# A change to a kernel

A Trainium2 kernel in raw Bass. Each change is traced through the code before it is run; then its result is given, and at the end why.

## The inputs

The reference program's inputs, by name, type and shape:

~~~text
x: float32 [8, 256, 256]
ctx_2048: float32 [8, 64, 256]
itok_Sx4_0_63: int32 [256, 4]
L0_xattn_desc_router: float32 [64, 256]
L0_xattn_W_q: float32 [256, 256]
L0_xattn_b_q: float32 [256]
L0_ffn_router_w: float32 [16, 256]
L0_ffn_e_bias: float32 [16]
L0_ffn_gate_up_proj: float32 [16, 192, 256]
L0_ffn_down_proj: float32 [16, 256, 96]
L0_ffn_shared_gate_w: float32 [96, 256]
L0_ffn_shared_up_w: float32 [96, 256]
L0_ffn_shared_down_w: float32 [256, 96]
L1_xattn_context_lens: int32 [1]
L1_xattn_Wq: float32 [256, 256]
L1_xattn_bq: float32 [256]
L1_xattn_gq: float32 [256]
L1_xattn_Wk: float32 [256, 256]
L1_xattn_bk: float32 [256]
L1_xattn_gk: float32 [256]
L1_xattn_Wv: float32 [256, 256]
L1_xattn_bv: float32 [256]
L1_xattn_Wk_img: float32 [256, 256]
L1_xattn_bk_img: float32 [256]
L1_xattn_gk_img: float32 [256]
L1_xattn_Wv_img: float32 [256, 256]
L1_xattn_bv_img: float32 [256]
L1_xattn_Wo: float32 [256, 256]
L1_xattn_bo: float32 [256]
L1_ffn_w_gate: float32 [8, 256]
L1_ffn_w1: float32 [8, 704, 256]
L1_ffn_w2: float32 [8, 256, 704]
L1_ffn_w3: float32 [8, 704, 256]
~~~

## The kernel

This version passes the check below. Parts that the changes do not touch are left out, as marked.

~~~python
import math
from contextlib import ExitStack
import numpy as np
import concourse.bass as bass
from concourse import mybir
F32 = mybir.dt.float32
BF16 = mybir.dt.bfloat16
F32R = mybir.dt.float32r
I32 = mybir.dt.int32
ALU = mybir.AluOpType
ACT = mybir.ActivationFunctionType
AX = mybir.AxisListType
P = 128
B, S, D = 8, 256, 256
KD = D // P
NT = B * S // P
TB = S // P
NK = 64
TOPK_SETS = 4
E0, I0 = 16, 96
C0 = E0 * I0 // P + 1
E1, I1 = 8, 704
C1 = -(-I1 // P)
# ... lines 24 to 29 left out
HALF1 = I1 // 2
W13 = 2 * I1
WE = KD * W13 + C1 * D
TOP1 = 2
NBLK = (TOP1 * NT * P - E1) // P + E1
NSRC = TOP1 * NT
# ... lines 36 to 41 stand in the diff
    return [float(v) for v in c.convert(kind=np.polynomial.Polynomial).coef]
def program(nc, x_in, ctx_in, ctxT_in, itok_in, descT_in, wq0_in, bq0_in, rw0_in, ebias_in,
            gu0_in, dn0_in, wq1_in, bq1_in, gq1_in, wk1_in, bk1_in, gk1_in, wv1_in, bv1_in,
            wo1_in, bo1_in, wg1_in, wexp_in, out_rows):
    with ExitStack() as st:
        def sb(name, shape, dt=F32):
# ... lines 48 to 54 stand in the diff
            with ExitStack() as scope:
                found, at = [], 0
                for name, first, columns in places:
                    if first > at:
                        scope.enter_context(nc.sbuf_tensor(f"before_{name}", [P, first - at], F32))
# ... lines 60 to 73 stand in the diff
            names = "abcd"[:len(shape)]
            if len(shape) > 1:
                v = v.rearrange(f"p ({' '.join(names)}) -> p {' '.join(names)}",
                                **dict(zip(names[:-1], shape)))
# ... lines 78 to 83 stand in the diff
        kvar = view(wexp, 4096, B * NK // P)
        krst = view(wexp, 4100, B * NK // P)
        kdiag = view(wexp, 4608, B * NK // P, P)
        bv_row = wexp[0:1, 5120:5120 + D]
        ms = view(wexp, 5632, NT, NK)
        picked = view(wexp, 6656, NT, NK)
        ex = view(wexp, 7680, NT, NK)
        wT = wexp[0:NK, 8704:8704 + NT * P]
        ctx_sb = wexp[0:NK, 10752:10752 + B * D].rearrange("p (b d) -> p b d", b=B)
        wq0 = view(wexp, 12800, KD, D)
        descT = view(wexp, 13312, KD, NK)
        route0 = view(wexp, 13440, KD, NK)
        negmask = view(wexp, 13568, TB, NK)
        hit = view(wexp, 13696, TB, NK)
        brow = wexp[0:1, 13824:13824 + NK]
        gu0 = view(wexp, late, KD, GU0)
        gu_high = view(gu_high_mem, 0, KD, GU0)
        gu_low = view(gu_low_mem, 0, KD, GU0)
        dn0 = view(wexp, late + KD * GU0, C0, D)
        dn_high = view(dn_high_mem, 0, C0, D)
        dn_low = view(dn_low_mem, 0, C0, D)
# ... lines 105 to 110 stand in the diff
        h_low = view(h_low_mem, 0, 2, 512)
        last = 7 * WE
        kbd = view(wexp, last, 2, KD * HALF)
        pT = view(wexp, last + 2048, 2, 8, P)
        bo_rows = view(wexp, last + 4096, D)
        xn = view(arena, 0, 2, TB, D)
        xn2 = view(arena, 2560, 2, TB, D)
        xn3 = view(arena, 2048, 2, TB, D)
        xn_of, bank_of = (xn, xn, xn2, xn3), (None, None, 5, 7)
        cT = arena[0:96, 0:1024].bitcast(BF16)
        c3 = arena[:, 1024:1792].bitcast(BF16).rearrange("p (t c) -> p t c", t=NT)
        spread = arena[0:96, 1792:2560].bitcast(BF16)
        sc0 = view(arena, 2560, NT, E0)
        sel0 = view(arena, 2816, NT, E0 + 4)
        rep0 = view(arena, 3136, NT, E0 + 4)
        cw0 = view(arena, 3456, NT, E0)
        res0 = view(arena, 3712, NT, E0)
        shift = view(arena, 0, H * NK)
        probs = view(arena, 1024, H * NK)
        sqT = view(arena, 1024, 2, KD, S)
        qt = view(arena, 3072, 2, KD, P)
        attT = view(arena, 3584, KD * P)
        rec1 = view(arena, 3840, P)
        attU = view(wexp, last + 1024, KD * P)
        srep1 = view(arena, 4096, P)
        filler = view(arena, 1024, D)
        li = view(arena, 1024, NT, E1)
        sh = view(arena, 1152, NT, E1)
        key = view(arena, 1280, NT, E1)
        zz = view(arena, 1408, NT, E1)
        po = view(arena, 1536, NT, E1)
# ... lines 142 to 153 stand in the diff
        ident = sb("ident", [P, P])
        identb = sb("identb", [P, P], BF16)
        ones = sb("ones", [P, P])
        st6 = sb("st6", [P, TB, 6])
        mv = sb("mv", [P, TB, 2])
# ... lines 159 to 170 left out
        bq0 = sb("bq0", [P, KD])
        rw0 = sb("rw0", [P, KD, E0])
        ebias = sb("ebias", [P, E0])
        wq1 = sb("wq1", [P, KD, D])
        wo1 = sb("wo1", [P, KD, D])
# ... lines 176 to 182 stand in the diff
        hmask = sb("hmask", [P, H // 2])
        gmask = sb("gmask", [P, H // 4])
        pmask = sb("pmask", [P, 2])
        mx1 = sb("mx1", [P, H])
        ssq = sb("ssq", [P, NT])
        rq = sb("rq", [P, NT])
        nmr = sb("nmr", [P, NT])
        small8 = sb("small8", [P, 3, E1])
# ... lines 191 to 199 left out
        slot_w = sb("slot_w", [P, NBLK])
        slot_row = sb("slot_row", [P, NBLK], I32)
        blkno = sb("blkno", [P, COLS])
        blk = sb("blk", [P, NBLK])
        blk_i = sb("blk_i", [P, NBLK], I32)
        m1 = sb("m1", [P, NT])
        ps = st.enter_context(nc.psum_tensor("ps", [P, 8 * 512], F32))
        def bank(i, n=1):
            return ps[:, 512 * i:512 * (i + n)]
        a_bias, a_exp, a_masked, a_max = sem("a_bias"), sem("a_exp"), sem("a_masked"), sem("a_max")
        a_mixed, a_picked, a_rec, a_route = sem("a_mixed"), sem("a_picked"), sem("a_rec"), sem("a_route")
        a_routed, a_scored, a_top, a_turned = sem("a_routed"), sem("a_scored"), sem("a_top"), sem("a_turned")
        a_wT, a_wts = sem("a_wT"), sem("a_wts")
        b_c3, b_cT, b_down, b_hidden = sem("b_c3"), sem("b_cT"), sem("b_down"), sem("b_hidden")
        b_high, b_low, b_max, b_mult = sem("b_high"), sem("b_low"), sem("b_max"), sem("b_mult")
        b_prod, b_routed, b_sig, b_silu = sem("b_prod"), sem("b_routed"), sem("b_sig"), sem("b_silu")
        b_spread, b_step, b_turned, b_up = sem("b_spread"), sem("b_step"), sem("b_turned"), sem("b_up")
        blk_ready, counted, fill_done, gg_ready = sem("blk_ready"), sem("counted"), sem("fill_done"), sem("gg_ready")
        g_mask = sem("g_mask")
        kept, res_done, rest_done, slots_known = sem("kept"), sem("res_done"), sem("rest_done"), sem("slots_known")
        w_high, w_low, xn_stored = sem("w_high"), sem("w_low"), sem("xn_stored")
        c_att, c_attU, c_biased, c_spread = sem("c_att"), sem("c_attU"), sem("c_biased"), sem("c_spread")
        rep_done = sem("rep_done")
        c_kbd, c_max, c_pT, c_probs = sem("c_kbd"), sem("c_max"), sem("c_pT"), sem("c_probs")
        c_proj, c_pv, c_q, c_qT = sem("c_proj"), sem("c_pv"), sem("c_q"), sem("c_qT")
        c_qt, c_rec, c_rq, c_scores = sem("c_qt"), sem("c_rec"), sem("c_rq"), sem("c_scores")
        c_shift, c_sq, c_ssq, c_turned = sem("c_shift"), sem("c_sq"), sem("c_ssq"), sem("c_turned")
        c_var = sem("c_var")
        d_added, d_columns, d_down, d_hT = sem("d_added"), sem("d_columns"), sem("d_down"), sem("d_hT")
        d_hidden, d_logits, d_max, d_onehot = sem("d_hidden"), sem("d_logits"), sem("d_max"), sem("d_onehot")
        d_placed, d_silu, d_step, d_turned = sem("d_placed"), sem("d_silu"), sem("d_step"), sem("d_turned")
        d_up, d_values, d_xt, d_xturned = sem("d_up"), sem("d_values"), sem("d_xt"), sem("d_xturned")
        d_y = sem("d_y")
        dve_const = sem("dve_const")
        in_bo, in_ctx, in_exp0, in_exp7 = sem("in_bo"), sem("in_ctx"), sem("in_exp0"), sem("in_exp7")
        in_ffn0, in_itok, in_kv, in_rest = sem("in_ffn0"), sem("in_itok"), sem("in_kv"), sem("in_rest")
        in_set0, in_x0, in_x1 = sem("in_set0"), sem("in_x0"), sem("in_x1")
        k_copied, k_diag, k_pow, k_psum = sem("k_copied"), sem("k_diag"), sem("k_pow"), sem("k_psum")
        k_scaled, k_spread, k_sum, k_var = sem("k_scaled"), sem("k_spread"), sem("k_sum"), sem("k_var")
        ln_copied, ln_mv, ln_rows, ln_rstd = sem("ln_copied"), sem("ln_mv"), sem("ln_rows"), sem("ln_rstd")
        ln_stats, ln_turned, ln_var = sem("ln_stats"), sem("ln_turned"), sem("ln_var")
        pool_fill, pool_slot, pool_step = sem("pool_fill"), sem("pool_slot"), sem("pool_step")
        s_mask, sel_done = sem("s_mask"), sem("sel_done")
# ... lines 243 to 248 stand in the diff
        NG = NT // 4
        def each(eng, n, lead, step, body):
            for i in range(lead):
                body(i, i)
            with eng.Fori(0, (n - lead) // step) as turn:
                for j in range(step):
                    body(turn * step + (lead + j), lead + j)
        block = st.enter_context(nc.Block())
        @block.sync
        def _(sp):
            x_v = x_in.rearrange("b (j p) d -> p (b j) d", p=P)
            half = 2 * TB
            rows_v = out_rows.rearrange("(t p) d -> p t d", p=P)
            sp.dma_start(x_sb[:, 0:half, :], x_v[:, 0:half, :]).then_inc(in_x0, 16)
            sp.dma_start(x_sb[:, half:NT, :], x_v[:, half:NT, :]).then_inc(in_x1, 16)
            sp.dma_start(wq0, wq0_in.rearrange("(k p) n -> p k n", p=P)).then_inc(in_set0, 16)
            sp.dma_start(descT, descT_in.rearrange("(k p) n -> p k n", p=P)).then_inc(in_set0, 16)
            sp.dma_start(bq0[:, :], bq0_in).then_inc(in_set0, 16)
            sp.dma_start(itok[:, :, :], itok_in.rearrange("(j p) k -> p j k", p=P)).then_inc(in_itok, 16)
            sp.dma_start(ctx_sb, ctx_in.rearrange("b n d -> n b d")).then_inc(in_ctx, 16)
            for k in range(KD):
                for m, src in enumerate((wk1_in, wv1_in)):
                    sp.dma_start(wkv[:, k, m, :], src[k * P:(k + 1) * P, :]).then_inc(in_kv, 16)
                for r in range(2):
                    sp.dma_start(ctxT[:, k, :, r, :], ctxT_in[k * P:(k + 1) * P, :].rearrange(
                        "p (b n) -> p b n", b=B)).then_inc(in_kv, 16)
            for m, src in enumerate((bq1_in, gq1_in, bk1_in, gk1_in)):
                sp.dma_start(vecs[:, m, :], src).then_inc(in_kv, 16)
            sp.dma_start(bv_row, bv1_in.unsqueeze(0)).then_inc(in_kv, 16)
            sp.dma_start(rw0[:, :, :], rw0_in.rearrange("(k p) n -> p k n", p=P)).then_inc(in_rest, 16)
            sp.dma_start(ebias[:, :], ebias_in.partition_broadcast(P)).then_inc(in_rest, 16)
            for k in range(KD):
                sp.dma_start(gu0[:, k, :], gu0_in[k * P:(k + 1) * P, :]).then_inc(in_ffn0, 16)
            sp.dma_start(dn0, dn0_in).then_inc(in_ffn0, 16)
            sp.dma_start(wq1[:, :, :], wq1_in.rearrange("(k p) n -> p k n", p=P)).then_inc(in_rest, 16)
            sp.dma_start(wo1[:, :, :], wo1_in.rearrange("(k p) n -> p k n", p=P)).then_inc(in_rest, 16)
            sp.dma_start(wg1[:, :, :], wg1_in.rearrange("(k p) n -> p k n", p=P)).then_inc(in_rest, 16)
            xn_v = xn_rows.rearrange("(t p) d -> p t d", p=P)
# ... lines 287 to 298 stand in the diff
                sp.dma_start(xn_v[:, 4 * q:4 * (q + 1), :], xr[:, 4 * q:4 * (q + 1), :]).then_inc(xn_stored, 16)
            sp.wait_ge(rest_done, 16)
# ... lines 301 to 306 stand in the diff
            pool.memset(ident[:, :], 0.0).then_inc(pool_step, 1)
            pool.memset(ones[:, :], 1.0).then_inc(pool_step, 1)
            pool.memset(hmask[:, :], 1.0).then_inc(pool_step, 1)
            pool.memset(mhalf[:, :], -0.5).then_inc(pool_step, 1)
            pool.iota(iota[:, :], [[1, P]], base=0, channel_multiplier=0,
# ... lines 312 to 340 left out
            def power_of(norm, b):
                pool.wait_ge(ln_var, norm * B + b + 1)
                pool.tensor_tensor(rstd[:, bass.ds(b * TB, TB)], ve[:, bass.ds(b * TB, TB)],
                                   mhalf[:, 0:1].broadcast_to([P, TB]), ALU.pow).then_inc(ln_rstd, 1)
            def power(norm):
                each(pool, B, 0, 2, lambda b, k: power_of(norm, b))
            pool.wait_ge(pool_step, 9)
            power(0)
            pool.memset(spread, 0.0).then_inc(pool_step, 1)
            v = spread.rearrange("p (e u) -> p e u", e=E0)
            for part in range(3):
                pool.wait_ge(pool_step, 10 + part)
                pool.affine_select(out=v, in_=v, compare_op=ALU.not_equal, fill=1.0, base=-32 * part,
                                   pattern=[[-1, E0], [0, I0]], channel_multiplier=1).then_inc(pool_step, 1)
            for k in range(KD):
                pool.wait_ge(w_high, k + 1)
                pool.tensor_tensor(gu_low[:, k, :], gu0[:, k, :], gu_high[:, k, :].bitcast(F32),
                                   ALU.subtract).then_inc(w_low, 1)
            pool.wait_ge(k_var, 1)
            pool.tensor_tensor(krst, kvar, mhalf[:, 0:1].broadcast_to([P, B * NK // P]), ALU.pow).then_inc(k_pow, 1)
            power(1)
            def low_rows(b):
                pool.wait_ge(b_routed, b + 1)
                pair = slice(b * S, (b + 1) * S)
                pool.tensor_tensor(xn_low[:, :, pair], xn_full[:, :, pair], xn_high[:, :, pair].bitcast(F32),
                                   ALU.subtract).then_inc(b_low, 1)
            for b in range(2):
                low_rows(b)
            pool.wait_ge(w_high, KD + 1)
# ... lines 370 to 376 stand in the diff
                for m in range(KD):
                    pool.tensor_tensor(
                        kbd[:, k % 2, m * HALF:(m + 1) * HALF].rearrange("p (h n) -> p h n", h=H // 4),
                        kT[:, m:m + 1, bass.ds(b * NK, NK)].broadcast_to([P, H // 4, NK]),
                        gmask[:, :].unsqueeze(2).broadcast_to([P, H // 4, NK]),
                        ALU.mult).then_inc(c_kbd, 1)
            pool.wait_ge(g_mask, 1)
            pool.wait_ge(x_new, XB)
# ... lines 385 to 388 left out
            def add_bias(b, k):
                pool.wait_ge(ln_rows, 2 * B + b + 1)
                o = x_sb[:, bass.ds(b * TB, TB), :]
                pool.tensor_tensor(o, o, bo_rows.unsqueeze(1).broadcast_to([P, TB, D]), ALU.add).then_inc(c_biased, 1)
            each(pool, B, 0, 2, add_bias)
# ... lines 394 to 397 left out
            power_of(3, 0)
            with pool.Fori(2, B // 2) as pair:
                for k in range(2):
                    diagonal(pair * 2 + k, 2 + k)
                    power_of(3, pair * 2 + k - 3)
            for b in range(B - 3, B):
                power_of(3, b)
# ... lines 405 to 414 left out
            def fetch(i):
                if i >= 2:
                    pool.wait_ge(d_xturned, i - 1)
                pool.indirect_dma_start(
                    out=xg[:, i % 2, :], out_offset=None, in_=xn_rows,
                    in_offset=bass.IndirectOffsetOnAxis(ap=slot_row[:, i:i + 1], axis=0)).then_inc(xg_in[i % 2], 16)
            def add_rows(i):
# ... lines 422 to 424 left out
                pool.indirect_dma_start(
                    out=out_rows, out_offset=bass.IndirectOffsetOnAxis(ap=slot_row[:, i:i + 1], axis=0),
                    in_=yb[:, i % 2, :], in_offset=None, compute_op=ALU.add).then_inc(d_added, 16)
# ... lines 428 to 434 left out
            for i in range(NBLK):
                add_rows(i)
                if i + 4 < NBLK:
                    fetch(i + 4)
        @block.scalar
        def _(act):
            def copy_batch(norm, b, k):
                act.wait_ge(ln_turned, norm * B + b + 1)
                act.activation(xnT[:, :, bass.ds(b * S, S)],
                               bank(bank_of[norm] or k % 2).rearrange("p (k n) -> p k n", k=KD),
                               ACT.Copy).then_inc(ln_copied, 1)
            def copy_rows(norm):
                each(act, B, 0, 2, lambda b, k: copy_batch(norm, b, k))
            act.wait_ge(a_route, 1)
            act.activation(route0, bank(6)[:, 0:KD * NK].rearrange("p (k n) -> p k n", k=KD),
                           ACT.Copy, scale=1.0 / math.sqrt(D)).then_inc(a_routed, 1)
            act.activation(brow, bank(6)[0:1, 256:256 + NK], ACT.Copy,
# ... lines 452 to 454 left out
            for k in range(KD):
                act.activation(gu_high[:, k, :], gu0[:, k, :], ACT.Copy).then_inc(w_high, 1)
            act.wait_ge(k_psum, 1)
            act.wait_ge(in_kv, 16 * 13)
            for m in range(KD):
                act.activation(kT[:, m, :], bank(6 + m), ACT.Identity, bias=vecs[:, 2, m:m + 1]).then_inc(k_copied, 1)
                act.activation(ksq[:, m, :], bank(6 + m), ACT.Square, bias=vecs[:, 2, m:m + 1]).then_inc(k_copied, 1)
            with act.Fori(0, B) as b:
                act.wait_ge(a_top, b * 2 + 2)
                for j in range(TB):
                    act.activation(ex[:, b * TB + j, :], ms[:, b * TB + j, :], ACT.Exp,
                                   bias=negm[:, bass.ds(b * TB + j, 1)]).then_inc(a_exp, 1)
            for q in range(NT // 4):
                act.wait_ge(a_turned, q + 1)
                act.activation(wT[:, q * 512:(q + 1) * 512], bank(4 + q % 2)[0:NK, :], ACT.Copy).then_inc(a_wT, 1)
            act.activation(dn_high, dn0, ACT.Copy).then_inc(w_high, 1)
            def copy_parts(b, k):
                act.wait_ge(ln_turned, B + b + 1)
                rows = bank(k % 2).rearrange("p (k n) -> p k n", k=KD)
                act.activation(xn_full[:, :, bass.ds(b * S, S)], rows, ACT.Copy)
                act.activation(xn_high[:, :, bass.ds(b * S, S)], rows, ACT.Copy).then_inc(ln_copied, 1)
            each(act, B, 0, 2, copy_parts)
            act.wait_ge(b_routed, B)
            act.activation(sc0, bank(3)[:, 0:NT * E0].rearrange("p (t e) -> p t e", t=NT), ACT.Sigmoid).then_inc(b_sig, 1)
            for g in range(4):
                act.wait_ge(b_turned, g + 1)
                act.activation(cT[:, g * 512:(g + 1) * 512], bank(4 + g % 2).bitcast(BF16)[0:96, 0:512],
                               ACT.Copy).then_inc(b_cT, 1)
            def silu_group(g, k):
                for c in range(C0):
                    i, rows = g * C0 + c, P if c < C0 - 1 else I0
                    act.wait_ge(b_up, i + 1)
                    if k or c >= 2:
                        act.wait_ge(b_prod, i if c == 0 else i - 1)
# ... lines 489 to 495 stand in the diff
                if k >= 2:
                    act.wait_ge(c_ssq, b - 1)
                for m in range(KD):
                    act.activation(sqT[:, k % 2, m, :], bank(2 + k % 2)[:, m * S:(m + 1) * S], ACT.Square,
                                   bias=vecs[:, 0, m:m + 1]).then_inc(c_sq, 1)
                    act.activation(xnT[:, m, bass.ds(b * S, S)], bank(2 + k % 2)[:, m * S:(m + 1) * S],
# ... lines 502 to 509 left out
            def pick_tile(t, k):
                if k >= 2:
                    act.wait_ge(c_scores, t - 1)
                act.activation(qt[:, k % 2, :, :], xnT[:, :, bass.ds(t * P, P)], ACT.Copy).then_inc(c_qt, 1)
            def exp_scores(t, k):
# ... lines 515 to 519 left out
                act.activation(probs, shift, ACT.Exp, scale=rq[:, bass.ds(t, 1)]).then_inc(c_probs, 1)
            def copy_probs(t, k):
# ... lines 522 to 524 left out
                act.activation(pT[:, k % 2, :, :], bank(2, 2).rearrange("p (c n) -> p c n", c=8),
                               ACT.Copy).then_inc(c_pT, 1)
            def copy_values(t):
# ... lines 528 to 530 left out
                act.activation(attU, bank(4)[:, 0:D], ACT.Copy).then_inc(c_attU, 1)
# ... lines 532 to 543 left out
                    copy_batch(3, t // 2 - 3, 0)
            copy_batch(3, B - 1, 1)
            act.wait_ge(d_logits, 1)
            act.wait_ge(xr_shift, 1)
            with act.Fori(0, NT) as t:
                act.activation(xr[:, t, 0:D], x_sb[:, t, :], ACT.Identity, bias=nmr[:, bass.ds(t, 1)],
# ... lines 550 to 557 stand in the diff
                    act.wait_ge(d_hidden, i)
                act.activation(sg1.rearrange("p (a n) -> p a n", a=2),
                               bank(0, 2).rearrange("p (a n) -> p a n", a=2)[:, :, 0:HALF1],
                               ACT.Silu).then_inc(d_silu, 1)
# ... lines 562 to 570 stand in the diff
        @block.tensor
        def _(pe):
            def turn_rows(norm, b, k):
                pe.wait_ge(ln_rows, norm * B + b + 1)
                if norm >= 2:
# ... lines 576 to 638 left out
            def mix(b):
                pe.wait_ge(a_wT, b // 2 + 1)
                if b >= 2:
                    pe.wait_ge(x_new, TB * (b - 1))
# ... lines 643 to 666 left out
            def in_parts(out, high, low, rows_high, rows_low, start, stop):
                pe.matmul(out, high, rows_high, start=start, stop=False, skip_group_check=True)
                pe.matmul(out, high, rows_low, start=False, stop=False, skip_group_check=True)
                return pe.matmul(out, low, rows_high, start=False, stop=stop, skip_group_check=True)
# ... lines 671 to 681 left out
            def down0(g, c, k):
                i, rows = g * C0 + c, P if c < C0 - 1 else I0
                if c == 0 and k:
                    pe.wait_ge(x_new, g * 2 + XA)
# ... lines 686 to 692 left out
            def ffn0_group(g, k):
# ... lines 694 to 696 left out
                for c in range(C0 - 1):
                    if k or c >= 1:
                        pe.wait_ge(b_mult, g * (C0 - 1) + c)
# ... lines 700 to 714 left out
            pe.wait_ge(b_cT, NG)
# ... lines 716 to 737 left out
            def queries_squares(b, k):
                queries(b, k)
                if k == 1:
                    pe.wait_ge(x_new, XB)
# ... lines 742 to 797 left out
            def project(t, k):
                pe.wait_ge(c_att, t + 1)
                if k:
                    pe.wait_ge(x_new, t + XB)
# ... lines 802 to 817 left out
            def route1(b):
                pe.wait_ge(ln_copied, 3 * B + b + 1)
                for t in range(b * TB, (b + 1) * TB):
                    for h in range(KD):
                        mm = pe.matmul(bank(0)[:, t * E1:(t + 1) * E1], xnT[:, h, t * P:(t + 1) * P], wg1[:, h, :],
                                       start=(h == 0), stop=(h == KD - 1))
                if b == B - 1:
                    mm.then_inc(d_logits, 1)
# ... lines 826 to 833 left out
            pe.matmul(bank(4)[:, 0:NT * E1], upper[:, :], keep.rearrange("p t e -> p (t e)"), start=True, stop=True)
            pe.matmul(bank(5)[:, 0:NT * E1], ones[:, :], keep.rearrange("p t e -> p (t e)"),
# ... lines 836 to 844 left out
            def turn_slots(i, k):
                pe.wait_ge(xg_in[k % 2], ((i // 2) * 16 if isinstance(i, int) else (i - k % 2) * 8) + 16)
                if k:
                    pe.wait_ge(d_xt, i)
                for h in range(KD):
                    mm = pe.transpose(bank(7)[:, h * P:(h + 1) * P], xg[:, k % 2, h * P:(h + 1) * P], ident[:, :])
                mm.then_inc(d_xturned, 1)
            def up1(i, k, expert):
# ... lines 853 to 881 stand in the diff
                return pe.value_load(at, min_val=0, max_val=(E1 - 1) * WE)
            def block_pe(i, k, more=True):
                up1(i, k, expert_of(i))
                if k:
                    down1(i - 1, k - 1, expert_of(i - 1))
                if more:
                    turn_slots(i + 1, k + 1)
                turn_hidden(i, k)
            pe.wait_ge(in_exp0, 16 * 7)
            pe.wait_ge(in_exp7, 16)
            turn_slots(0, 0)
            pe.wait_ge(blk_ready, 1)
            each(pe, NBLK - 1, 2, 2, block_pe)
            block_pe(NBLK - 1, 2, False)
            down1(NBLK - 1, 2, expert_of(NBLK - 1))
        @block.vector
        def _(dve):
            def stats(norm, b):
                dve.memset(carrier[:, :], 0.0)
                for j in range(TB):
                    dve.bn_stats(st6[:, j, :], x_sb[:, b * TB + j, :]).then_inc(ln_stats, 1)
# ... lines 903 to 907 left out
                dve.tensor_copy(mean[:, bass.ds(b * TB, TB)], mv[:, :, 0])
                dve.tensor_scalar(ve[:, bass.ds(b * TB, TB)], mv[:, :, 1], 1e-5, None,
                                  ALU.add).then_inc(ln_var, 1)
            def rows_of(norm, b, k):
# ... lines 912 to 914 left out
                for j in range(TB):
                    t = b * TB + j
                    to = xn_of[norm]
                    r = dve.tensor_scalar(to[:, k % 2, j, :], x_sb[:, t, :], mean[:, bass.ds(t, 1)],
                                          rstd[:, bass.ds(t, 1)], ALU.subtract, ALU.mult)
# ... lines 920 to 952 left out
            dve.tensor_scalar(negmask, negmask, 1.0, -NEG, ALU.subtract, ALU.mult).then_inc(s_mask, 1)
# ... lines 954 to 977 left out
            def mix_values(b, k):
                dve.wait_ge(v_psum, b + 1)
                o = vbd[:, b, :, :].rearrange("p a (r n) -> p a r n", r=2)
                half = pmask[:, :].unsqueeze(1)
                dve.tensor_tensor(o, bank(4 + k % 2)[:, 0:D].rearrange("p (a r n) -> p a r n", a=8, r=2),
                                  half.unsqueeze(3).broadcast_to([P, 8, 2, HD]), ALU.mult).then_inc(v_ready, 1)
# ... lines 984 to 993 left out
            def weigh_sets(t, k):
                dve.wait_ge(a_exp, t + 1)
                dve.wait_ge(a_picked, t + 1)
                dve.scalar_tensor_tensor(out=ms[:, t, :], in0=picked[:, t, :], scalar=1.0e38, in1=ex[:, t, :],
                                         op0=ALU.is_gt, op1=ALU.mult, accum_out=sums[:, bass.ds(t, 1)]).then_inc(a_wts, 1)
# ... lines 999 to 1012 left out
            def mix_sets(b, k):
                dve.wait_ge(a_mixed, b + 1)
                for j in range(TB):
                    t = b * TB + j
                    dve.scalar_tensor_tensor(out=x_sb[:, t, :], in0=bank(6 + k % 2)[:, j * D:(j + 1) * D],
                                             scalar=recs[:, bass.ds(t, 1)], in1=x_sb[:, t, :],
                                             op0=ALU.mult, op1=ALU.add).then_inc(x_new, 1)
                dve.wait_ge(x_new, b * TB + TB)
# ... lines 1021 to 1030 left out
            dve.memset(arena[:, 1024:1792], 0.0).then_inc(b_step, 1)
# ... lines 1032 to 1056 left out
            dve.tensor_tensor(res0, cw0, c3[:, :, 0:E0], ALU.subtract).then_inc(b_step, 1)
# ... lines 1058 to 1060 left out
            dve.tensor_tensor(c3[:, :, 64:64 + E0], res0, c3[:, :, 32:32 + E0], ALU.subtract).then_inc(b_c3, 1)
            def add_ffn0(g):
                dve.wait_ge(b_down, g * C0 + C0)
                for j in range(2):
                    t = g * 4 + j * 2
                    o = x_sb[:, bass.ds(t, 2), :].rearrange("p t d -> p (t d)")
                    dve.tensor_tensor(o, o, bank(6 + j), ALU.add).then_inc(x_new, 1)
            def ffn0_group(g, k):
                if k:
                    add_ffn0(g - 1)
                for c in range(C0):
# ... lines 1072 to 1076 left out
                    if c < C0 - 1:
                        dve.wait_ge(b_spread, g * (C0 - 1) + c + 1)
                        dve.tensor_tensor(hm0[:, c % 2, :], hm0[:, c % 2, :], bank(4), ALU.mult).then_inc(b_mult, 1)
                        dve.wait_ge(b_mult, g * (C0 - 1) + c + 1)
# ... lines 1081 to 1084 left out
                    for j in range(2):
                        cols = slice(j * 256, (j + 1) * 256)
                        dve.tensor_tensor(h_low[0:rows_, c % 2, cols], hm0[0:rows_, c % 2, cols],
                                          h_high[0:rows_, c % 2, cols].bitcast(F32), ALU.subtract).then_inc(b_hidden, 1)
                    if k and c in (1, 3):
                        dve.wait_ge(x_new, g * 2 + XA)
# ... lines 1091 to 1095 left out
            dve.wait_ge(x_new, XB)
# ... lines 1097 to 1106 left out
            def centre(t):
# ... lines 1108 to 1110 left out
                dve.tensor_tensor(shift.rearrange("p (h n) -> p h n", h=H),
                                  bank(0, 2).rearrange("p (h n) -> p h n", h=H),
                                  mx1[:, :].unsqueeze(2).broadcast_to([P, H, NK]), ALU.subtract).then_inc(c_shift, 1)
# ... lines 1114 to 1122 left out
            def add_att(t, k):
                dve.wait_ge(c_proj, t + 1)
                dve.tensor_tensor(x_sb[:, t, :], x_sb[:, t, :], bank(6)[:, 0:D], ALU.add).then_inc(x_new, 1)
            for t in range(NT + 3):
# ... lines 1127 to 1138 left out
                if t >= 4 and t % 2 == 0:
                    dve.wait_ge(x_new, t - 3 + XB + 1)
# ... lines 1141 to 1153 left out
            dve.wait_ge(d_logits, 1)
# ... lines 1155 to 1188 left out
            step(dve.tensor_tensor(slot, slot, bank(4)[:, 0:NT * E1].rearrange("p (t e) -> p t e", t=NT), ALU.add))
# ... lines 1190 to 1192 left out
            step(dve.tensor_scalar(nb, nb, ROUND, None, ALU.subtract))
            step(dve.tensor_copy(nbs[0], nb))
            for n, d in enumerate((1, 2, 4)):
                a, b = nbs[n % 2], nbs[1 - n % 2]
                dve.tensor_copy(b[:, 0:d], a[:, 0:d])
                step(dve.tensor_tensor(b[:, d:E1], a[:, d:E1], a[:, 0:E1 - d], ALU.add))
            upto = nbs[1]
            step(dve.tensor_tensor(nb, upto, nb, ALU.subtract))
            step(dve.tensor_scalar(nb, nb, float(P), 1.0, ALU.mult, ALU.add))
            step(dve.tensor_tensor(slot, slot, nb.unsqueeze(1).broadcast_to([P, NT, E1]), ALU.add))
# ... lines 1203 to 1207 left out
            step(dve.scalar_tensor_tensor(out=place[:, 1, :], in0=sums[:, :], scalar=-1.0, in1=m1[:, :],
                                          op0=ALU.add, op1=ALU.subtract))
# ... lines 1210 to 1213 left out
            step(dve.tensor_tensor(po, po, slot, ALU.subtract))
            dve.tensor_reduce(weight[:, 1, :], po, AX.X, ALU.add)
            step(dve.tensor_scalar(column[:, :, :], column[:, :, :], ROUND, None, ALU.subtract))
# ... lines 1217 to 1219 left out
            step(dve.tensor_tensor(weight[:, :, :], weight[:, :, :], weight_high[:, :, :].bitcast(F32), ALU.subtract))
            dve.wait_ge(pool_slot, 5)
            step(dve.tensor_tensor(rowval[:, :, :], token[:, :].unsqueeze(1).broadcast_to([P, 2, NT]),
                                   inblock[:, :, :], ALU.subtract))
# ... lines 1224 to 1234 left out
            dve.tensor_scalar(slot_row[:, :], bank(6)[:, 0:NBLK], norow[:, 0:1], None, ALU.add).then_inc(slots_known, 1)
            step(dve.tensor_copy(slot_w[:, :], bank(6)[:, COLS:COLS + NBLK]))
            dve.tensor_tensor(slot_w[:, :], slot_w[:, :], bank(6)[:, 2 * COLS:2 * COLS + NBLK], ALU.add).then_inc(slots_known, 1)
            step(dve.tensor_scalar(blk[:, :], blkno[:, 0:NBLK], upto[:, 0:1], None, ALU.is_ge))
            for e in range(1, E1 - 1):
                step(dve.scalar_tensor_tensor(out=blk[:, :], in0=blkno[:, 0:NBLK], scalar=upto[:, e:e + 1], in1=blk[:, :],
                                              op0=ALU.is_ge, op1=ALU.add))
            dve.tensor_scalar(blk_i[:, :], blk[:, :], float(WE), None, ALU.mult).then_inc(blk_ready, 1)
            dve.wait_ge(slots_known, 2)
            def weighted(i, k):
                dve.wait_ge(d_down, i + 1)
                if k >= 2:
# ... lines 1247 to 1253 stand in the diff
                dve.tensor_tensor(h1.rearrange("p (a n) -> p a n", a=2),
                                  sg1.rearrange("p (a n) -> p a n", a=2),
                                  bank(2, 2).rearrange("p (a n) -> p a n", a=2)[:, :, 0:HALF1],
# ... lines 1257 to 1264 stand in the diff
    from concourse.bass_utils import run_bass_kernel_spmd as _run
    g = {name: np.asarray(a) for name, a in inputs.items()}
    gu, dn = g["L0_ffn_gate_up_proj"], g["L0_ffn_down_proj"]
    chunks = E0 * I0 // P
    gate = gu[:, 0:I0, :].reshape(chunks, P, D)
# ... lines 1270 to 1272 left out
    dn0 = np.zeros((P, C0, D), dn.dtype)
# ... lines 1274 to 1276 left out
    wexp = np.zeros((P, E1, WE), w1.dtype)
    for e in range(E1):
        for k in range(KD):
            wexp[:, e, k * W13:k * W13 + I1] = w1[e].T[k * P:(k + 1) * P]
            wexp[:, e, k * W13 + I1:(k + 1) * W13] = w3[e].T[k * P:(k + 1) * P]
        for c in range(C1):
            n = min(P, I1 - c * P)
            wexp[0:n, e, KD * W13 + c * D:KD * W13 + (c + 1) * D] = w2[e].T[c * P:c * P + n]
    def columns(vector):
        return vector.reshape(KD, P).T
    arrays = {
# ... lines 1288 to 1293 left out
        "wo1": g["L1_xattn_Wo"], "bo1": g["L1_xattn_bo"], "wg1": g["L1_ffn_w_gate"].T, "wexp": wexp,
# ... lines 1295 to 1297 left out
    for name, a in arrays.items():
        a = np.ascontiguousarray(a)
        feed[f"in_{name}"] = a
        args.append(nc.dram_tensor(f"in_{name}", a.shape, mybir.dt.from_np(a.dtype), kind="ExternalInput").ap())
    args.append(nc.dram_tensor("out_rows", ((NT + 1) * P, D), F32, kind="ExternalOutput").ap())
    program(nc, *args)
    return _run(nc, [feed], core_ids=[0]).results[0]["out_rows"][0:NT * P].reshape(B, S, D)
~~~

## The check

Each version is built for the chip and then run in the instruction-level simulator with its race detector on. The run must end, and the outputs must be finite and agree with the reference within bounds. A version can fail by a data race, a semaphore race, a deadlock, NaN or inf, wrong values, a read of memory that it has not written, or a refusal by the build. The simulator fills memory that was never written with NaN and refuses most reads of bytes that still belong to an earlier tile.

## Change 1, to the kernel above

~~~diff
--- before.py
+++ after.py
@@ -36,6 +36,9 @@
 COLS = NBLK + NBLK % 2
 BATCH = 4
 HALF = H // 4 * NK
+PART = 512
+NPART = E1 * WE // PART
+U1 = KD * W13
 def exp_coefficients(degree=8):
     z = np.linspace(-1, 0, 4001)
     c = np.polynomial.chebyshev.Chebyshev.fit(z, np.exp(z), degree, domain=[-1, 0])
@@ -48,7 +51,6 @@
             return st.enter_context(nc.sbuf_tensor(name, shape, dt))
         def sem(name):
             return st.enter_context(nc.semaphore(name))
-        x_sb = sb("x_sb", [P, NT, D])
         late = 5 * WE
         GU0 = 2 * E0 * I0 + 2 * I0
         def parts_over(*places):
@@ -60,14 +62,19 @@
                     found.append(scope.enter_context(nc.sbuf_tensor(name, [P, columns], F32R)))
                     at = first + columns
             return found
+        up_low_mem, down_low_mem = parts_over(("up_low", 0, 2 * U1), ("down_low", 2 * U1, 5 * 2 * D))
+        x_sb = sb("x_sb", [P, NT, D])
         xn_high_mem, = parts_over(("xn_high", 0, KD * NT * P))
         xmem = sb("xmem", [P, NT * D])
-        xn_low_mem, dn_high_mem, h_low_mem, gu_high_mem, gu_low_mem, dn_low_mem, h_high_mem = parts_over(
-            ("xn_low", 0, KD * NT * P), ("dn_high", 5120, C0 * D), ("h_low", 12800, 2 * 512),
-            ("gu_high", 13888, KD * GU0), ("gu_low", late, KD * GU0), ("dn_low", late + KD * GU0, C0 * D),
+        w_hi, = parts_over(("w_hi", 0, E1 * WE))
+        xn_low_mem, dn_high_mem, part_hi_mem, part_lo_mem, h_low_mem, gu_high_mem, gu_low_mem, dn_low_mem, h_high_mem = parts_over(
+            ("xn_low", 0, KD * NT * P), ("dn_high", 5120, C0 * D), ("part_hi", 10496, 2 * PART),
+            ("part_lo", 11520, 2 * PART), ("h_low", 12800, 2 * 512), ("gu_high", 13888, KD * GU0), ("gu_low", late, KD * GU0), ("dn_low", late + KD * GU0, C0 * D),
             ("h_high", late + KD * GU0 + C0 * D + 2048, 2 * 512))
         wexp = sb("wexp", [P, E1 * WE])
         onehot_mem, placed_mem = parts_over(("onehot", 2176, 2 * BATCH * P), ("placed", 3200, 2 * BATCH * 3 * COLS))
+        x_high_mem, x_low_mem, hT_high_mem, hT_low_mem = parts_over(
+            ("x_high", 0, 2 * KD * P), ("x_low", 512, 2 * KD * P), ("hT_high", 2432, C1 * P), ("hT_low", 3200, C1 * P))
         arena = sb("arena", [P, 4224])
         def view(tensor, first, *shape):
             v = tensor[:, first:first + int(np.prod(shape))]
@@ -78,6 +85,8 @@
             return v
         xnT = view(xmem, 0, KD, NT * P)
         xr = view(xmem, 0, NT, D)
+        kT_mem = sb("kT", [P, KD * B * NK])
+        kT = view(kT_mem, 0, KD, B * NK)
         ctxT = view(wexp, 0, KD, B, 2, NK)
         wkv = view(wexp, 2048, KD, 2, D)
         ksq = view(wexp, 3072, KD, B * NK)
@@ -105,6 +114,9 @@
         xn_high = view(xn_high_mem, 0, KD, NT * P)
         xn_full = view(wexp, 0, KD, NT * P)
         xn_low = view(xn_low_mem, 0, KD, NT * P)
+        part_w = view(wexp, 8448, 4, PART)
+        part_hi = view(part_hi_mem, 0, 2, PART)
+        part_lo = view(part_lo_mem, 0, 2, PART)
         sg0 = view(wexp, late + KD * GU0 + C0 * D, 2, 512)
         hm0 = view(wexp, late + KD * GU0 + C0 * D + 1024, 2, 512)
         h_high = view(h_high_mem, 0, 2, 512)
@@ -142,12 +154,16 @@
         keep = view(arena, 1664, NT, E1)
         slot = view(arena, 1792, NT, E1)
         cum = view(arena, 1920, 2, NT, E1)
-        xt1 = view(arena, 0, 2, KD, P)
-        sg1 = view(arena, 512, I1)
-        h1 = view(arena, 1216, I1)
-        hT = view(arena, 2176, C1, P)
-        xg = view(arena, 2944, 2, D)
-        yb = view(arena, 3456, 2, D)
+        x_high = view(x_high_mem, 0, 2, KD, P)
+        x_low = view(x_low_mem, 0, 2, KD, P)
+        sg1 = view(arena, 1024, I1)
+        h1 = view(arena, 1728, I1)
+        hT_high = view(hT_high_mem, 0, C1, P)
+        hT_low = view(hT_low_mem, 0, C1, P)
+        up_low = view(up_low_mem, 0, 2, U1)
+        down_low = view(down_low_mem, 0, 5 * 2, D)
+        xg = view(kT_mem, 0, 2, D)
+        yb = view(kT_mem, 512, 2, D)
         onehot = view(onehot_mem, 0, 2, BATCH, P)
         placed = view(placed_mem, 0, 2, BATCH, 3 * COLS)
         incolumn = view(arena, 0, 2, BATCH, COLS)
@@ -176,7 +192,6 @@
         vecs = sb("vecs", [P, 4, KD])
         gg = sb("gg", [P, KD])
         wg1 = sb("wg1", [P, KD, E1])
-        kT = sb("kT", [P, KD, B * NK])
         vbd = sb("vbd", [P, B, H // 2, 2 * HD])
         ssel = sb("ssel", [P, KD, 2 * HD])
         srep0 = sb("srep0", [P, P])
@@ -243,6 +258,13 @@
         v_psum, v_ready = sem("v_psum"), sem("v_ready")
         x_new = sem("x_new")
         xr_rows, xr_shift = sem("xr_rows"), sem("xr_shift")
+        p_hi, p_lo = sem("p_hi"), sem("p_lo")
+        p_in = [sem(f"p_in{n}") for n in range(4)]
+        hi_out, lo_out = [sem("hi_out0"), sem("hi_out1")], [sem("lo_out0"), sem("lo_out1")]
+        in_up, in_down, in_tail = [sem("in_up0"), sem("in_up1")], [sem("in_down0"), sem("in_down1")], sem("in_tail")
+        d_xhigh, d_hTlow = sem("d_xhigh"), sem("d_hTlow")
+        w_hi_rows = nc.dram_tensor("w_hi_rows", (P, E1 * WE), F32, kind="Internal").ap()
+        w_lo_rows = nc.dram_tensor("w_lo_rows", (P, E1 * WE), F32, kind="Internal").ap()
         xn_rows = nc.dram_tensor("xn_rows", ((NT + 1) * P, D), F32, kind="Internal").ap()
         xg_in = [sem("xg_in0"), sem("xg_in1")]
         XA, XB, XC = NT, NT + NT // 2, 2 * NT + NT // 2
@@ -287,12 +309,30 @@
             sp.wait_ge(pool_fill, 1)
             sp.dma_start(xn_v[:, NT, :], filler).then_inc(fill_done, 16)
             sp.dma_start(rows_v[:, NT, :], filler).then_inc(rest_done, 16)
+            w_flat = wexp_in.rearrange("p e c -> p (e c)")
+            def load_part(n):
+                if n >= 4:
+                    sp.wait_ge(p_lo, n - 3)
+                sp.dma_start(part_w[:, n % 4, :], w_flat[:, n * PART:(n + 1) * PART]).then_inc(p_in[n % 4], 16)
+            sp.wait_ge(x_new, XA)
+            for n in range(3):
+                load_part(n)
+            for n in range(NPART):
+                if n + 3 < NPART:
+                    load_part(n + 3)
+                sp.wait_ge(p_hi, n + 1)
+                sp.dma_start(w_hi_rows[:, n * PART:(n + 1) * PART], part_hi[:, n % 2, :].bitcast(F32)).then_inc(hi_out[n % 2], 16)
+                sp.wait_ge(p_lo, n + 1)
+                sp.dma_start(w_lo_rows[:, n * PART:(n + 1) * PART], part_lo[:, n % 2, :].bitcast(F32)).then_inc(lo_out[n % 2], 16)
             sp.wait_ge(b_down, 4 * C0)
+            for n in range(2):
+                sp.wait_ge(hi_out[n], 16 * (NPART // 2))
+                sp.wait_ge(lo_out[n], 16 * (NPART // 2))
             sp.dma_start(bo_rows, bo1_in.partition_broadcast(P)).then_inc(in_bo, 16)
             for e in range(7):
-                sp.dma_start(wexp[:, e * WE:(e + 1) * WE], wexp_in[:, e, :]).then_inc(in_exp0, 16)
+                sp.dma_start(w_hi[:, e * WE:(e + 1) * WE].bitcast(F32), w_hi_rows[:, e * WE:(e + 1) * WE]).then_inc(in_exp0, 16)
             sp.wait_ge(x_new, XC)
-            sp.dma_start(wexp[:, last:last + WE], wexp_in[:, 7, :]).then_inc(in_exp7, 16)
+            sp.dma_start(w_hi[:, last:last + WE].bitcast(F32), w_hi_rows[:, last:last + WE]).then_inc(in_exp7, 16)
             sp.dma_start(rows_v[:, 0:NT, :], x_sb[:, :, :]).then_inc(res_done, 16)
             for q in range(NT // 4):
                 sp.wait_ge(xr_rows, 4 * (q + 1))
@@ -301,6 +341,23 @@
             sp.wait_ge(fill_done, 16)
             sp.wait_ge(res_done, 16)
             sp.wait_ge(xn_stored, 16 * NT // 4)
+            def load_low(i, k):
+                expert = sp.value_load(blk_i[0:1, i:i + 1], min_val=0, max_val=(E1 - 1) * WE)
+                if k >= 2:
+                    sp.wait_ge(d_up, i - 1)
+                sp.dma_start(up_low[:, k % 2, :].bitcast(F32), w_lo_rows[:, bass.ds(expert, U1)]).then_inc(in_up[k % 2], 16)
+                if k >= 2:
+                    sp.wait_ge(d_down, i - 1)
+                sp.dma_start(down_low[:, 4 * (k % 2):4 * (k % 2) + 4, :].bitcast(F32), w_lo_rows[:, bass.ds(expert + U1, 4 * D)].rearrange(
+                    "p (c d) -> p c d", d=D)).then_inc(in_down[k % 2], 16)
+                if k >= 1:
+                    sp.wait_ge(d_down, i)
+                sp.dma_start(down_low[:, 8:10, :].bitcast(F32), w_lo_rows[:, bass.ds(expert + (U1 + 4 * D), 2 * D)].rearrange(
+                    "p (c d) -> p c d", d=D)).then_inc(in_tail, 16)
+            sp.wait_ge(blk_ready, 1)
+            sp.wait_ge(d_logits, 1)
+            for i in range(NBLK):
+                load_low(i, i)
             sp.wait_ge(d_added, 16 * NBLK)
         @block.gpsimd
         def _(pool):
@@ -370,7 +427,19 @@
             pool.tensor_tensor(dn_low, dn0, dn_high.bitcast(F32), ALU.subtract).then_inc(w_low, 1)
             for b in range(2, B):
                 low_rows(b)
-            power(2)
+            def low_part(n):
+                pool.wait_ge(p_hi, n + 1)
+                if n >= 2:
+                    pool.wait_ge(lo_out[n % 2], 16 * (n // 2))
+                pool.tensor_tensor(part_lo[:, n % 2, :], part_w[:, n % 4, :], part_hi[:, n % 2, :].bitcast(F32),
+                                   ALU.subtract).then_inc(p_lo, 1)
+            for g in range(NG):
+                for n in range(NPART // NG):
+                    low_part(g * (NPART // NG) + n)
+                    if g and n in (2, 5):
+                        power_of(2, 2 * g - 2 + n // 5)
+            power_of(2, B - 2)
+            power_of(2, B - 1)
             def diagonal(b, k):
                 if k >= 2:
                     pool.wait_ge(c_scores, (b - 1) * TB)
@@ -489,7 +558,16 @@
                     act.activation(sg0[0:rows, c % 2, :], bank(c % 2)[0:rows, :], ACT.Silu).then_inc(b_silu, 1)
                     if k and c in (9, 11):
                         copy_batch(2, g * 2 - 2 + (c - 9) // 2, 0)
-            each(act, NG, 1, 1, silu_group)
+                    for n in range(g * 17 + c + (c + 2) // 3, g * 17 + min(c + 1 + (c + 3) // 3, 17)):
+                        high_part(n)
+            def high_part(n):
+                act.wait_ge(p_in[n % 4], 16 * (n // 4 + 1))
+                if n >= 2:
+                    act.wait_ge(hi_out[n % 2], 16 * (n // 2))
+                    act.wait_ge(p_lo, n - 1)
+                act.activation(part_hi[:, n % 2, :], part_w[:, n % 4, :], ACT.Copy).then_inc(p_hi, 1)
+            for g in range(NG):
+                silu_group(g, g)
             act.wait_ge(in_rest, 16 * 5)
             def queries(b, k):
                 act.wait_ge(c_q, b + 1)
@@ -550,8 +628,8 @@
                                scale=rstd[:, bass.ds(t, 1)]).then_inc(xr_rows, 1)
             def copy_slot_rows(i, k):
                 act.wait_ge(d_xturned, i + 1)
-                act.activation(xt1[:, k % 2, :, :], bank(7)[:, 0:D].rearrange("p (k n) -> p k n", k=KD),
-                               ACT.Copy).then_inc(d_xt, 1)
+                act.activation(x_high[:, k % 2, :, :], bank(7)[:, 0:D].rearrange("p (k n) -> p k n", k=KD),
+                               ACT.Copy).then_inc(d_xhigh, 1)
             def block_act(i, k, more=True):
                 act.wait_ge(d_up, i + 1)
                 if k:
@@ -562,9 +640,12 @@
                 if more:
                     copy_slot_rows(i + 1, k + 1)
                 act.wait_ge(d_turned, i + 1)
-                act.activation(hT[:, 0:C1 - 1, :], bank(4, 2)[:, 0:(C1 - 1) * P].rearrange("p (c n) -> p c n", n=P),
+                if k:
+                    act.wait_ge(d_down, i)
+                act.activation(hT_high[:, 0:4, :], bank(4).rearrange("p (c n) -> p c n", n=P),
                                ACT.Copy).then_inc(d_hT, 1)
-                act.activation(hT[0:64, C1 - 1, :], bank(4, 2)[0:64, (C1 - 1) * P:C1 * P], ACT.Copy).then_inc(d_hT, 1)
+                act.activation(hT_high[:, 4, :], bank(5)[:, 0:P], ACT.Copy)
+                act.activation(hT_high[0:64, 5, :], bank(5)[0:64, P:2 * P], ACT.Copy).then_inc(d_hT, 1)
             copy_slot_rows(0, 0)
             each(act, NBLK - 1, 2, 2, block_act)
             block_act(NBLK - 1, 2, False)
@@ -853,29 +934,35 @@
                 pe.wait_ge(d_xt, i + 1)
                 if k:
                     pe.wait_ge(d_hidden, i)
+                pe.wait_ge(in_up[k % 2], ((i // 2) * 16 if isinstance(i, int) else (i - k % 2) * 8) + 16)
                 for part in range(2):
                     for half in range(2):
                         for h in range(KD):
                             col = h * W13 + part * I1 + half * HALF1
-                            mm = pe.matmul(bank(2 * part + half)[:, 0:HALF1], xt1[:, k % 2, h, :],
-                                           wexp[:, bass.ds(expert + col, HALF1)], start=(h == 0), stop=(h == KD - 1))
+                            mm = in_parts(bank(2 * part + half)[:, 0:HALF1], x_high[:, k % 2, h, :], x_low[:, k % 2, h, :],
+                                          w_hi[:, bass.ds(expert + col, HALF1)], up_low[:, k % 2, col:col + HALF1],
+                                          h == 0, h == KD - 1)
                 mm.then_inc(d_up, 1)
             def turn_hidden(i, k):
                 pe.wait_ge(d_hidden, i + 1)
                 if k:
-                    pe.wait_ge(d_hT, i * 2)
+                    pe.wait_ge(d_hTlow, i * 2)
                 for c in range(C1):
                     n = min(P, I1 - c * P)
                     mm = pe.transpose(bank(4, 2)[0:n, c * P:(c + 1) * P], h1[:, c * P:c * P + n], ident[:, :])
                 mm.then_inc(d_turned, 1)
             def down1(i, k, expert):
-                pe.wait_ge(d_hT, i * 2 + 2)
+                pe.wait_ge(d_hTlow, i * 2 + 2)
                 if k:
                     pe.wait_ge(d_y, i)
+                pe.wait_ge(in_down[k % 2], ((i // 2) * 16 if isinstance(i, int) else (i - k % 2) * 8) + 16)
                 for c in range(C1):
                     n = min(P, I1 - c * P)
-                    mm = pe.matmul(bank(6)[:, 0:D], hT[0:n, c, :], wexp[0:n, bass.ds(expert + (KD * W13 + c * D), D)],
-                                   start=(c == 0), stop=(c == C1 - 1))
+                    if c == 4:
+                        pe.wait_ge(in_tail, i * 16 + 16)
+                    mm = in_parts(bank(6)[:, 0:D], hT_high[0:n, c, :], hT_low[0:n, c, :],
+                                  w_hi[0:n, bass.ds(expert + (U1 + c * D), D)],
+                                  down_low[0:n, 4 * (k % 2) + c if c < 4 else 4 + c, :], c == 0, c == C1 - 1)
                 mm.then_inc(d_down, 1)
             def expert_of(i):
                 at = blk_i[0:1, i:i + 1] if isinstance(i, int) else blk_i[0:1, bass.ds(i, 1)]
@@ -1247,7 +1334,19 @@
                     dve.wait_ge(d_added, (i - 1) * 16)
                 dve.tensor_scalar(yb[:, k % 2, :], bank(6)[:, 0:D], slot_w[:, bass.ds(i, 1)], None,
                                   ALU.mult).then_inc(d_y, 1)
-            def block_dve(i, k):
+            def low_rows(i, k):
+                dve.wait_ge(d_xhigh, i + 1)
+                dve.tensor_tensor(x_low[:, k % 2, :, :], bank(7)[:, 0:D].rearrange("p (k n) -> p k n", k=KD),
+                                  x_high[:, k % 2, :, :].bitcast(F32), ALU.subtract).then_inc(d_xt, 1)
+            def low_hidden(i, k):
+                dve.wait_ge(d_hT, i * 2 + 1)
+                dve.tensor_tensor(hT_low[:, 0:4, :], bank(4).rearrange("p (c n) -> p c n", n=P),
+                                  hT_high[:, 0:4, :].bitcast(F32), ALU.subtract).then_inc(d_hTlow, 1)
+                dve.wait_ge(d_hT, i * 2 + 2)
+                dve.tensor_tensor(hT_low[:, 4, :], bank(5)[:, 0:P], hT_high[:, 4, :].bitcast(F32), ALU.subtract)
+                dve.tensor_tensor(hT_low[0:64, 5, :], bank(5)[0:64, P:2 * P], hT_high[0:64, 5, :].bitcast(F32),
+                                  ALU.subtract).then_inc(d_hTlow, 1)
+            def block_dve(i, k, more=True):
                 dve.wait_ge(d_silu, i + 1)
                 if k:
                     dve.wait_ge(d_turned, i)
@@ -1257,8 +1356,12 @@
                                   ALU.mult).then_inc(d_hidden, 1)
                 if k:
                     weighted(i - 1, k - 1)
+                if more:
+                    low_rows(i + 1, k + 1)
+                low_hidden(i, k)
+            low_rows(0, 0)
             each(dve, NBLK - 1, 4, 2, block_dve)
-            block_dve(NBLK - 1, 4)
+            block_dve(NBLK - 1, 4, False)
             weighted(NBLK - 1, 4)
 def kernel(**inputs):
     import concourse.bacc as _bacc
~~~

### Trace

1. The hunks in order.
- New constants `PART`, `NPART`, `U1`.
- `x_sb` is allocated after the overlay `up_low`/`down_low`. Overlays `w_hi`, `part_hi`, `part_lo` go on `wexp`, and `x_high`, `x_low`, `hT_high`, `hT_low` on `arena`.
- `kT` becomes a view of `kT_mem`. `part_w` is a `wexp` view. `sg1` and `h1` move in `arena`, and `xg`, `yb` move to `kT_mem`.
- 17 semaphores and two DRAM tensors are added.
- SP gains a split pipeline, reloads into `w_hi`, and `load_low`.
- Pool gains `low_part`, interleaved with `power_of(2, ..)`. ACT gains `high_part`, and `silu_group` is unrolled.
- Expert blocks: ACT writes `x_high`/`hT_high`, DVE writes the low parts, and PE uses `in_parts` (banks 0-3 and 6).

2. Sizes. W13 = 1408, C1 = 6, WE = 2816 + 1536 = 4352, E1*WE = 34816, NPART = 68, U1 = 2816, C0 = 13, NG = 4, NBLK = 31 + 8 = 39. `up_low` takes 5632 columns and `down_low` 2560, in all 8192 = `x_sb` 4096 + `xmem` 4096. The overlay therefore ends where `xmem` ends. `w_hi` equals `wexp`, and `kT_mem` keeps 1024 columns. Growth is nil.

3. Do the `wexp` pieces collide? `dn_high` is 5120..8448, `part_w` 8448..10496, `part_hi` ..11520, `part_lo` ..12544, `h_low` from 12800, `gu_high` from 13888. They are disjoint. The older tenants are `ex` to 8704, `wT` 8704..10752 and `ctx_sb` 10752..12800. SP waits `x_new, XA` = 16, the count after the last `mix_sets`. That one reads what `mix` made from `wT` and `ctx_sb`, and the weights in `wT` derive from `ex`. The first part load comes behind all of them.

4. Does `silu_group` cover all parts? For c = 0 the range is 0..2, c = 1 gives 2, c = 2 gives 3, c = 3 gives 4,5, c = 6 gives 8,9, c = 9 gives 12,13, and c = 12 gives 16 (min with 17). That is 17 per group and 68 in all, in order. k = g keeps the truth values that the old `each` passed.

5. Ring waits. Load n waits `p_lo, n - 3`, so part n-4 is subtracted: n = 4 needs 1, n = 67 needs 64. ACT at n = 2 waits `hi_out[0]` ≥ 16 and `p_lo` ≥ 1. Pool at n = 2 waits `lo_out[0]` ≥ 16. Could two DMAs share a semaphore in flight? Store n follows `p_hi, n + 1`, which ACT gave only after store n-2 had fully counted. A load on `p_in[n % 4]` follows the subtraction of the part loaded four before. Each semaphore has one DMA in flight, as the Trainium skill's DMA page asks. The finals are 16*34 = 544 on each parity, and SP waits for them before the reload.

6. Can Pool, ACT and DVE lock? In group g ≥ 1 Pool stops after local part 2 for `power_of(2, 2g-2)`, which needs DVE's statistics at c = 1. ACT issues local part 2 at c = 1, after that chunk's Silu. Local 4 needs low part 2, already done. Local 5 (c = 3) needs low part 3, so it waits for DVE's c = 1. Of ACT's work in the group, DVE there needs only Silu 0 and 1, which precede. The second stop, after local 5, waits for DVE's c = 3. ACT first feels it at local 8 (c = 6). Silu 3 was issued long before. `copy_batch` at c = 9 and 11 follows ACT's local parts up to 11 and 14, so Pool can reach both powers beforehand. Batches run 0,1 / 2,3 / 4,5, then 6,7, so `ln_rstd` keeps its order. No cycle.

7. SP waits `pool_fill` ahead of the part loads. Its increment is left out. In the old order SP passed that wait before `in_bo`, and `add_bias` on Pool needs `bo_rows`. `filler` lies on `c3`, in use in the first expert layer's routing. The printed Pool lines between the start and `diagonal` hold no fill, so the omitted place is most plausibly the early one. It is not visible.

8. Reload of `w_hi`. Experts 0-6 cover 0..30464 and are issued after `b_down, 4 * C0` and all stores. PE's last reads of `xn_low`, `gu_high`, `dn_high` are behind `b_down`. Expert 7 keeps its `XC` wait. DRAM reads follow the store counts.

9. `load_low` over `x_sb` and `xmem`. Before it SP waits `res_done` (reads of `x_sb`), `xn_stored` 64 (reads of `xr`, after all ACT `xr_rows`), and `d_logits` (PE's reads of `xnT`). DVE's norm-3 reads and Pool's bias adds precede the logits. `blk_ready` orders the register load from `blk_i`. Bounds: 30464 + 2816 + 1536 = 34816, the exact end.

10. `load_low` against PE. i = 0 and 1: up and down load freely. Tail 1 waits `d_down, 1`. i = 2: up waits `d_up, 1`, down `d_down, 1`, tail `d_down, 2`. PE order is up1(i), down1(i-1), turn_slots, turn_hidden. up1(2) needs load 2, which SP reaches after down1(0), run in PE block 1. down1(1) follows up1(2), whose load precedes tail 2 on SP. i = 38: up waits 37, tail waits 38, and down1(37) runs in block 38. PE's dynamic wait gives for i = 3: (3-1)*8+16 = 32, the second DMA of that parity. Chunk map: c = 4,5 take slots 8,9, matching `down_low[:, 8:10, :]`. Closed.

11. Arena. `x_high` 0..512, `x_low` ..1024, `sg1` ..1728, `h1` ..2432, `hT_high` ..3200, `hT_low` ..3968, under 4224. Earlier tenants (`onehot`, `placed`, `slot`, `keep`) feed the bank 6 result whose reading gives `slots_known`. The first writer, ACT after `d_xturned`, depends on a fetch that uses `slot_row`. `xg` on `kT`: `kT`'s last printed reader is `diagonal`, whose `c_kbd` feeds the scores and so the logits and slots.

12. Bank 7. ACT copies, then `d_xhigh`; DVE subtracts, then `d_xt`. PE's `turn_slots(i)` waits `d_xt, i`, so both readers are done and never overlap. `x_high[(i+1)%2]` was read by up1(i-1), and ACT has waited `d_up, i + 1`. `x_low` is covered through `d_silu, i + 1`.

13. Banks 4 and 5. ACT reads 4 (`d_hT` 2i+1), then 5 (2i+2). DVE reads 4 after the first and 5 after the second, so concurrent reads are in different banks. The PSUM page makes same-bank reads an error, and these waits avoid it. PE's next `turn_hidden` waits `d_hTlow, i * 2`. `hT_high` is held by `d_down, i`, and `hT_low` inherits that through `d_hT`. Rows 64..127 of chunk 5 are never read, since n = 64.

14. Block deadlock. DVE block i: hidden, weighted(i-1) (`d_down` i), low_rows(i+1) (`d_xhigh` i+2), low_hidden(i). PE's down1(i-1) needs `d_hTlow` 2i, from DVE block i-1. `turn_slots(i+1)` follows it and `turn_hidden(i)` needs only `d_hidden`. The order closes.

15. Operands. DVE subtractions take one PSUM input each. Pool touches SBUF only. `in_parts` starts at h == 0 or c == 0, and later products add. Widths are 352 and 256, within a bank. DMAs into F32R tensors are bitcast to F32, so HWDGE casts nothing; the values were rounded by ACT or Pool before DRAM. Whether the builder insists on a rounding producer for an F32R operand, the Trainium skill does not say. Indexing `kT` as a view serves its printed uses.

16. Forecast: no fault was found on the printed lines. The riskiest new access is `load_low` writing over `x_sb` and `xr`, closed by `sp.wait_ge(xn_stored, 16 * NT // 4)` with `res_done` and `d_logits`. What remains open is the omitted `pool_fill` and a possible builder rule on F32R fed by DMA. The version should pass.

Verdict before the run: it passes the check (chance of passing: 77 in 100).

### Result

The version passed the check. It also gave the right result on a Trainium2 chip.

## Why change 1 passed

A near version failed with a data race:

~~~text
RaceCondition: Single-core race (core 0)
READ(wexp) without proper synchronization with prior op WRITE(wexp) that updates p_in1 to 96, but this READ only waited on p_in1 >= 80. The prior op is SDMA packets on HWDGE queue of SP (qSPDynamicHW) engines 0,1,2,3,4,5,6,7,8,9,10,11,12,13,14,15 (#87 on engine 0).
Prior Instruction I-195 :  SP DMACopy wait:S[p_lo]>=18 out=[dt.float32@wexp_set+8960:[[34816, 128], [1, 512]]] in=[dt.float32@in_wexp_set+10752:[[34816, 128], [1, 512]]] queue=qSPDynamicHW mode=Copy oob_is_err=True cce_op=AluOpType.bypass single_packet=False ant_dge_precooked=True  update:S[p_in1]+=16
[cut]
~~~

From that version to this one:

~~~diff
--- before.py
+++ after.py
@@ -343,6 +343,5 @@
             sp.wait_ge(xn_stored, 16 * NT // 4)
             def load_low(i, k):
-                at = blk_i[0:1, i:i + 1] if isinstance(i, int) else blk_i[0:1, bass.ds(i, 1)]
-                expert = sp.value_load(at, min_val=0, max_val=(E1 - 1) * WE)
+                expert = sp.value_load(blk_i[0:1, i:i + 1], min_val=0, max_val=(E1 - 1) * WE)
                 if k >= 2:
                     sp.wait_ge(d_up, i - 1)
@@ -358,5 +357,6 @@
             sp.wait_ge(blk_ready, 1)
             sp.wait_ge(d_logits, 1)
-            each(sp, NBLK, 3, 2, load_low)
+            for i in range(NBLK):
+                load_low(i, i)
             sp.wait_ge(d_added, 16 * NBLK)
         @block.gpsimd
@@ -437,7 +437,6 @@
                 for n in range(NPART // NG):
                     low_part(g * (NPART // NG) + n)
-                if g:
-                    power_of(2, 2 * g - 2)
-                    power_of(2, 2 * g - 1)
+                    if g and n in (2, 5):
+                        power_of(2, 2 * g - 2 + n // 5)
             power_of(2, B - 2)
             power_of(2, B - 1)
@@ -560,5 +559,5 @@
                     if k and c in (9, 11):
                         copy_batch(2, g * 2 - 2 + (c - 9) // 2, 0)
-                    for n in range(g * 17 + c + (c + 2) // 3, g * 17 + c + 1 + (c + 3) // 3):
+                    for n in range(g * 17 + c + (c + 2) // 3, g * 17 + min(c + 1 + (c + 3) // 3, 17)):
                         high_part(n)
             def high_part(n):
~~~

The place most easily broken is the four-slot `part_w` ring, which is safe only if ACT reads each part once. SP reloads a slot after `sp.wait_ge(p_lo, n - 3)`, which counts Pool's subtractions. Pool subtracts after `p_hi`, so the reload comes behind one ACT read and one Pool read, and nothing would hold it for a second ACT read.

The line that keeps this right ends in `g * 17 + min(c + 1 + (c + 3) // 3, 17)`. At c = 12 the start is 16 and the unclipped end is 13 + 5 = 18. The clip leaves part 16 only, so each group makes 17 parts and four groups make 68.

The near version lacked the clip: group 0 made parts 16 and 17, and group 1 made 17 again at c = 0. The message fits. `in_wexp_set+10752` is 21 * 512, `wexp_set+8960` is 8448 + 512 (slot 1), and `S[p_lo]>=18` is load 21. A reader that waited `p_in1 >= 80` is part 17, 16 * (17 // 4 + 1). The reader's name is cut; likely it is ACT's repeated `high_part(17)`, since Pool's `low_part` waits on `p_hi`. Part 17's first subtraction already lets load 21 go. The rule, that a read must be ordered with the write to its slot, comes from the message.

The trace in hindsight. The forecast was right. Step 4 decided it: it ran the ranges, reached 17 per group and 68 in all, and named the clip at c = 12. Step 5 adds the reload rule, n = 4 needing `p_lo` 1 and n = 67 needing 64. Recounted, one clause is too narrow: step 14 says that `turn_hidden(i)` needs only `d_hidden`, but it also waits `d_hTlow, i * 2`, as step 13 has it. PE's `down1(i - 1)` has already waited for that count, so the order still closes.

Step 7 rested on the left-out `pool_fill` increment and guessed an early place; the pass shows that this wait causes no deadlock. Step 15 left open whether the builder accepts F32R operands filled by DMA; the build accepted them. Step 6 also leaned on left-out DVE and PE lines, and the pass agrees with it.

To carry over. When ring work is spread over an unrolled loop by a computed range, evaluate the range at the last trip and add up the parts per group, since a part handled twice reads a slot that the reload wait no longer protects.
